# A change to a kernel

A Trainium2 kernel in raw Bass. Each change is traced through the code before it is run; then its result is given, and at the end why.

## The inputs

From the reference program:

~~~python
kernel_name = 'mk_gnn_preln_d2_gnn_r8_45eb65'
~~~

The reference program's inputs, by name, type and shape:

~~~text
x: float32 [12500, 64]
src: int32 [200000]
dst: int32 [200000]
edge_attr_64: float32 [200000, 64]
L0_gnn_W1l: float32 [64, 64]
L0_gnn_W1r: float32 [64, 64]
L0_gnn_b1: float32 [64]
L0_gnn_W2l: float32 [64, 64]
L0_gnn_W2r: float32 [64, 64]
L0_gnn_b2: float32 [64]
L1_gnn_W1: float32 [192, 64]
L1_gnn_b1: float32 [64]
L1_gnn_W2: float32 [64, 64]
L1_gnn_b2: float32 [64]
~~~

## The kernel

This version passes the check below. Parts that the changes do not touch are left out, as marked.

~~~python
from contextlib import ExitStack
import concourse.bass as bass
from concourse import mybir
P = 128
N = 12500
E = 200000
D = 64
D1 = D + 1
BT = 30
BE = BT * P
NB = -(-E // BE)
FULL = E // BE
REST = E - FULL * BE
W = P
W_SHIFT = 7
WINDOWS = N // W + 1
ROWS = WINDOWS * W
LAST = N - (WINDOWS - 1) * W
GW = 7
GROUPS = WINDOWS // GW
SW = 2 * W
SW_SHIFT = 8
SRC_WINDOWS = -(-N // SW)
GU = 7
NG = SRC_WINDOWS // GU
SLOTS = SRC_WINDOWS * P
RING_ROWS = SLOTS + BE
# ... lines 28 to 30 left out
ET = 6
ES = BT // ET
SUB = ET * P
REST_P = REST // ET
# ... lines 35 to 38 left out
PT = 10
# ... lines 40 to 45 left out
EARLY, ROUND, ROUNDS, STARTED = 10, 5, 8, 3
LONG = (ROUND + 1) * NG
NORMAL, FIRST_EARLY, RB = NB - EARLY, FULL - EARLY, ROUND
# ... lines 49 to 51 left out
EARLY_ROWS = 3
# ... lines 53 to 57 left out
AX = mybir.AxisListType.X
F32 = mybir.dt.float32
BF16 = mybir.dt.bfloat16
I32 = mybir.dt.int32
# ... lines 62 to 65 left out
class Own:
    def __init__(self, nc, own, name):
        self.nc, self.own, self.name, self.all = nc, own, name, []
    def tmp(self, s, shape, dt=F32):
        return self.own.enter_context(self.nc.sbuf_tensor(f"{self.name}_{s}", shape, dt))
    def psum(self, s, shape, dt=F32):
        return self.own.enter_context(self.nc.psum_tensor(f"{self.name}_{s}", shape, dt))
# ... lines 73 to 78 left out
    def sems(self, *names):
        return [self.sem(s) for s in names]
# ... lines 81 to 89 left out
def link(eng, ins, sem, value):
    ins.then_inc(sem, 1)
    eng.wait_ge(sem, value)
MANY = 1 << 20
# ... lines 94 to 103 left out
def wide(v, n, shape):
    return v.unsqueeze(n).to_broadcast(shape)
# ... lines 106 to 111 left out
def norm_vector(dve, k, s, part_ready, between=None):
    n = WINDOWS // s.parts
    for i in range(s.parts):
        part = slice(i * n, (i + 1) * n)
        part_ready(i, part)
        link(dve, dve.tensor_reduce(s.sum[:, part], k.x[:, part, :], AX, ALU.add), s.step, i + 1)
        dve.scalar_tensor_tensor(k.centred[:, part, :], wide(s.sum[:, part], 2, [P, n, D]), -1.0 / D, k.x[:, part, :],
                                 ALU.mult, ALU.add).then_inc(s.centred, 1)
    if between is not None:
        between()
    for i in range(s.parts):
        part = slice(i * n, (i + 1) * n)
        dve.wait_ge(s.squared, i + 1)
        last = dve.tensor_reduce(s.var[:, part], s.square[:, part, :], AX, ALU.add)
    link(dve, last, s.step, s.parts + 1)
    dve.tensor_scalar(s.var[:], s.var[:], 1.0 / D, EPS, ALU.mult, ALU.add).then_inc(s.var_ready, 1)
# ... lines 128 to 142 left out
class Norm:
    def __init__(self, k, o):
# ... lines 145 to 147 left out
        self.step, self.centred, self.squared, self.var_ready, self.root_ready = o.sems("step", "centred", "squared", "var_ready", "root_ready")
def constants(nc, ctx, k):
    def sb(name, shape, dt=F32):
        return ctx.enter_context(nc.sbuf_tensor(name, shape, dt))
    def dram(name, shape, dt=F32):
        return nc.dram_tensor(name, shape, dt).ap()
# ... lines 154 to 157 left out
    k.ident = sb("ident", [P, P])
    k.ident_b = sb("ident_b", [P, P], BF16)
    k.before_b, k.ones_b = sb("before_b", [P, P], BF16), sb("ones_b", [P, P], BF16)
    k.iota = sb("iota", [P, SW])
    k.iota_b, k.nodes_b = sb("iota_b", [P, P], BF16), sb("nodes_b", [P, SW], BF16)
    k.later_tile = sb("later_tile", [P, 2 * BT], BF16)
    k.part_no = sb("part_no", [P, 1])
    k.node_of = sb("node_of", [P, 2])
    k.spare_row = sb("spare_row", [P, BT])
    k.conv_w = dram("conv_w", [2, D, 2 * D])
# ... lines 168 to 175 stand in the diff
    k.slot_src = sb("slot_src", [P, NB, SRC_WINDOWS], BF16)
    k.slot_dst = sb("slot_dst", [P, NB, SRC_WINDOWS], BF16)
    k.x = sb("x", [P, WINDOWS, D])
    k.rstd = sb("rstd", [P, WINDOWS])
    k.inv_count = sb("inv_count", [P, WINDOWS])
    k.acc = sb("acc", [P, WINDOWS + 2, D1])
    k.parts = sb("parts", [P, WINDOWS, PARTS, D], BF16)
    k.parts_table = dram("parts_table", [ROWS, PARTS * D], BF16)
    k.ids = dram("ids", [2, NB, BE], I32)
    k.b_table = dram("b_table", [ROWS + SW, PARTS * D], BF16)
    k.slot_rows = dram("slot_rows", [NB, SLOTS], BF16)
    k.dst_rows = dram("dst_rows", [NB, BE], BF16)
# ... lines 188 to 193 stand in the diff
        o = Own(nc, own, "setup")
        norm_own = Own(nc, own, "norm0")
        norm = Norm(k, norm_own)
        spare = k.parts[0:NB].rearrange("q w i d -> q (w i d)").bitcast(F32)
        ids = [spare[:, 0:BE].bitcast(I32), k.acc[0:NB].rearrange("q w d -> q (w d)")[:, 0:BE].bitcast(I32)]
        ids_f = [k.acc[0:NB].rearrange("q w d -> q (w d)")[:, 0:BE], spare[:, BE:2 * BE]]
        d_rows = o.tmp("d_rows", [NB, BT, P], BF16)
        dst_f, src_i, window_i = o.tmp("dst_f", [P, NB, BT])[:], o.tmp("src_i", [P, NB, BT], I32), o.tmp("window_i", [P, NB, BT], I32)
        zeros, w_rows = o.tmp("zeros", [P, 2, PARTS * D], BF16), o.tmp("w_rows", [D, 4, D])
        conv_w = o.tmp("conv_w", [D, 2, 2 * D])
        ones = o.tmp("ones", [P, P])
# ... lines 205 to 211 stand in the diff
        tile_groups = [(t, min(t + AT, BT)) for t in range(0, BT, AT)]
        half = len(tile_groups)
        pieces = ((0,), (1, 2), (3, 4), (5, 6))
        x_landed = several(len(pieces), o.sem, "x_landed")
        ids_landed, ids_stored = ([o.sem(f"{s}_{what}") for s in ("src", "dst")] for what in ("landed", "stored"))
        cleared, ids_cleared, x_cleared, masks, w_landed, dst_float, src_float, relative, ids_turned, ids_kept = o.sems(
            "cleared", "ids_cleared", "x_cleared", "masks", "w_landed", "dst_float", "src_float", "relative", "ids_turned", "ids_kept")
        blocks_made, blocks_stored, offset_landed, row_landed, zeros_stored, w_turned, step, d_rows_made, d_rows_stored = o.sems(
            "blocks_made", "blocks_stored", "offset_landed", "row_landed", "zeros_stored", "w_turned", "step", "d_rows_made", "d_rows_stored")
        conv_w_kept, conv_w_stored = o.sems("conv_w_kept", "conv_w_stored")
# ... lines 222 to 225 left out
        def _(sp):
            most = NB // 16 * 16
            def load_ids(name, to, landed):
                for part in (slice(0, most), slice(most, FULL)):
                    sp.dma_start(to[part], io[name][part.start * BE:part.stop * BE].rearrange("(q e) -> q e", e=BE)).then_inc(landed, 16)
                sp.dma_start(to[FULL:NB, 0:REST], io[name][FULL * BE:E].rearrange("(q e) -> q e", q=1)).then_inc(landed, 16)
            def store(to, of, stored):
                for part in (slice(0, most), slice(most, FULL), slice(FULL, NB)):
                    sp.dma_start(to[part], of[part]).then_inc(stored, 16)
# ... lines 235 to 238 left out
            x = windows_of_rows(io["x"][0:(WINDOWS - 1) * W, :])
# ... lines 240 to 242 left out
            sp.dma_start(k.x[0:LAST, WINDOWS - 1, :], io["x"][(WINDOWS - 1) * W:N, :]).then_inc(x_landed[-1], 16)
            load_ids("src", ids[0], ids_landed[0])
            for i in (1, 0):
                sp.wait_ge(ids_landed[i], 16 * 3)
                store(k.ids[i], ids[i], ids_stored[i])
            sp.wait_ge(blocks_made, 1)
# ... lines 249 to 264 stand in the diff
                sp.wait_ge(stored, 16 * 3)
        @block.scalar
        def _(act):
            for i, name in enumerate(("L0_gnn_W1l", "L0_gnn_W1r", "L0_gnn_W2l", "L0_gnn_W2r")):
                act.dma_start(w_rows[:, i, :], io[name]).then_inc(w_landed, 16)
            w1 = io["L1_gnn_W1"]
            for to, name in ((k.conv_b[0], "L0_gnn_b1"), (k.conv_b[1], "L0_gnn_b2"), (k.edge_b1, "L1_gnn_b1")):
                act.dma_start(to[:], io[name].rearrange("(a d) -> a d", a=1).to_broadcast([P, D])).then_inc(w_landed, 16)
# ... lines 273 to 275 left out
            act.dma_start(windows_of_rows(k.b_table[ROWS:ROWS + SW, :]), zeros[:]).then_inc(zeros_stored, 16)
            def keep_ids(i):
                for g in range(i * half, (i + 1) * half):
                    t0, t1 = tile_groups[g % half]
                    to = (dst_f, src_i)[g // half]
                    act.wait_ge(ids_turned, g + 1)
                    act.copy(to.rearrange("p b t -> p t b")[:, t0:t1, :] if g < half else to[:].rearrange("p b t -> p t b")[:, t0:t1, :],
# ... lines 283 to 285 left out
            act.wait_ge(zeros_stored, 16)
            act.wait_ge(w_landed, 16 * 9)
        @block.gpsimd
        def _(pool):
# ... lines 290 to 293 left out
            pool.iota(k.spare_row[:], [[P, BT]], base=SLOTS, channel_multiplier=1, allow_small_or_imprecise_dtypes=True).then_inc(masks, 1)
            pool.wait_ge(cleared, 1)
            pool.affine_select(out=k.ident[:], in_=k.ident[:], pattern=[[-1, P]], compare_op=ALU.not_equal, fill=1.0,
                               base=0, channel_multiplier=1).then_inc(masks, 1)
            pool.affine_select(out=ones[:], in_=ones[:], pattern=[[1, P]], compare_op=ALU.is_gt, fill=0.0,
                               base=0, channel_multiplier=-1).then_inc(masks, 1)
# ... lines 300 to 304 left out
            for j in range(ES):
                last = pool.tensor_scalar(d_rows[:, j * ET:(j + 1) * ET, :], ids_f[1][:, j * SUB:(j + 1) * SUB].rearrange("q (p t) -> q t p", t=ET),
                                          beyond_f[:, j:j + 1], None, ALU.subtract)
            last.then_inc(d_rows_made, 1)
        @block.tensor
        def _(pe):
            pe.wait_ge(masks, 3)
# ... lines 312 to 328 left out
        def _(dve):
            dve.memset(ids[1][32:NB, REST:], N).then_inc(ids_cleared, 1)
            dve.memset(ids[0][32:NB, REST:], NONE * SW).then_inc(ids_cleared, 1)
# ... lines 332 to 343 left out
            link(dve, dve.tensor_reduce(lowest_f[:], dst.rearrange("q (j e) -> q j e", j=ES), AX, ALU.min), step, 2)
            link(dve, dve.tensor_reduce(least_f[:], lowest_f[:], AX, ALU.min), step, 3)
            dve.tensor_scalar(beyond_f[:], lowest_f[:], least_f[:, 0:1], None, ALU.subtract)
            dve.tensor_scalar(dst, dst, least_f[:, 0:1], 1.0, ALU.subtract, ALU.add).then_inc(relative, 1)
            dve.tensor_copy(lowest[:], lowest_f[:])
# ... lines 349 to 355 stand in the diff
                        dve.wait_ge(x_landed[j], 32 if j == len(pieces) - 1 else 16)
            def keep_weights():
                dve.wait_ge(w_turned, 1)
                dve.tensor_copy(conv_w[:].rearrange("d i c -> d (i c)"), w_ps[:, 0:4, :].rearrange("i s o -> i (s o)")).then_inc(conv_w_kept, 1)
                for to, mask in ((k.ident_b, k.ident), (k.before_b, ones)):
                    dve.tensor_copy(to[:], mask[:])
                dve.tensor_copy(k.iota_b[:], k.iota[:, 0:P])
                dve.tensor_scalar(k.nodes_b[:], k.iota[:], 1.0, None, ALU.add)
# ... lines 364 to 379 stand in the diff
        self.attr = edge_attr[0:FULL * BE, :].rearrange("(p t) d -> p t d", t=ET)
        self.loaded, self.tiles = 0, 0
    def load(self, eng, upto):
        while self.loaded < min(upto, EARLY_LAST):
            if self.loaded >= EARLY_BUFS:
                self.wait_chunk(eng, self.loaded - EARLY_BUFS)
            self.load_to(eng, self.loaded, self.rows[self.loaded % EARLY_BUFS])
            self.loaded += 1
    def load_to(self, eng, c, rows):
        at = (ES * FIRST_EARLY + c) * P
        eng.dma_start(rows[:], self.attr[at:at + P]).then_inc(self.k.early_landed[c % EARLY_BUFS], 16)
    def wait_chunk(self, eng, c):
        eng.wait_ge(self.k.early_scattered[c % EARLY_BUFS], 16 * ET * (c // EARLY_BUFS + 1))
    def send(self, pool, c, t, rows, index):
        if t == 0:
            pool.wait_ge(self.k.early_landed[c % EARLY_BUFS], 16 * (c // EARLY_BUFS + 1))
        pool.indirect_dma_start(self.k.early_sorted, bass.IndirectOffsetOnAxis(ap=index, axis=0),
                                rows[:, t, :], None).then_inc(self.k.early_scattered[c % EARLY_BUFS], 16)
    def scatter(self, pool, tiles):
        for at in range(self.tiles, min(self.tiles + tiles, EARLY_LAST * ET)):
            self.send(pool, at // ET, at % ET, self.rows[at // ET % EARLY_BUFS], self.index[:, at:at + 1])
# ... lines 401 to 404 left out
class EarlyTables:
    def __init__(self, nc, own, k):
# ... lines 407 to 411 left out
        self.index_made, self.turned, self.kept, self.stored = o.sems("index_made", "turned", "kept", "stored")
# ... lines 413 to 418 left out
    def turn(self, pe):
        for i, (e0, e1) in enumerate(self.pairs):
            of = self.k.slot_dst[:, FIRST_EARLY + e0:FIRST_EARLY + e1, :].rearrange("p e w -> p (e w)")
# ... lines 422 to 429 left out
    def store(self, sp):
        sp.wait_ge(self.kept, 1)
        for i, (e0, e1) in enumerate(self.pairs):
            sp.dma_start(self.k.early_dst[e0:e1].rearrange("e (w p) -> (e w) p", p=P), self.dst_rows[0:(e1 - e0) * SRC_WINDOWS, i, :]).then_inc(self.stored, 16)
class Bias:
    def __init__(self, o, k, row):
        self.k, self.row = k, row
        self.bias, self.some, self.masked = o.tmp("bias", [P, D]), o.tmp("some", [P, WINDOWS]), o.tmp("masked", [P, GROUPS, GW, D])
        self.counted, self.landed, self.spread, self.added = o.sems("bias_counted", "bias_landed", "bias_spread", "bias_added")
    def count(self, dve):
        dve.tensor_scalar(self.some[:], self.k.acc[:, 0:WINDOWS, D], 1.0, None, ALU.min).then_inc(self.counted, 1)
    def add(self, pool):
        pool.dma_start(self.bias[:], self.row.rearrange("(a d) -> a d", a=1).to_broadcast([P, D])).then_inc(self.landed, 16)
# ... lines 443 to 445 left out
        for g in range(GROUPS):
            pool.tensor_tensor(self.masked[:, g], wide(self.bias[:], 1, shape), wide(self.some[:, g * GW:(g + 1) * GW], 2, shape), ALU.mult).then_inc(self.spread, 1)
            pool.wait_ge(self.spread, g + 1)
            at = self.k.x[:, g * GW:(g + 1) * GW, :]
            pool.tensor_tensor(at, at, self.masked[:, g], ALU.add).then_inc(self.added, 1)
def project(nc, k, name, weights, feed, relu, table, keep, steps=False, out=None, resident=False, early=0, tables=False, bias_of=None):
    with ExitStack() as own:
        o = Own(nc, own, name)
        cols = max(part.stop for part, _ in weights)
        turns = GW // 2 + 1
        stage, h_t = pair(o.tmp, "stage", [P, 2 * turns, D]), pair(o.tmp, "h_t", [P, turns, P])
        both_w, w_landed = o.tmp("both_w", [P, 2, cols]), o.sem("w_landed")
# ... lines 458 to 462 left out
        staged, turned, h_t_ready, product, kept = o.sems("staged", "turned", "h_t_ready", "product", "kept")
        first_ready, second_ready, rows_ready = o.sems("first_ready", "second_ready", "rows_ready") if split else (None, None, None)
        step = o.sem("step") if steps else None
        bias = Bias(o, k, bias_of) if bias_of is not None else None
        tables = EarlyTables(nc, own, k) if tables else None
        stored = pair(o.sem, "stored") if table is not None or not resident else None
# ... lines 469 to 471 left out
        last = GROUPS - 1
# ... lines 473 to 486 left out
        def _(dve):
# ... lines 488 to 491 left out
            def take(g, h, used, n):
                if not split:
                    dve.wait_ge(product, g + 1)
                    if bias is not None:
                        dve.wait_ge(bias.added, g + 1)
                    if n >= 2:
                        dve.wait_ge(stored[h], 16 * used)
                    keep(dve, rows_ps[h][:, 0:GW, 0:cols], g, rows[h], step).then_inc(kept, 1)
# ... lines 500 to 502 left out
                keep(dve, rows_ps[h][:, 0:GW, D:cols], g, None, step).then_inc(kept, 1)
# ... lines 504 to 576 left out
        def _(sp):
            to = windows_of_rows(out[0:(WINDOWS - 1) * W, :] if out is not None else table[0:ROWS, :])
# ... lines 579 to 610 left out
class Sorting:
    def __init__(self, k, o):
# ... lines 613 to 621 left out
        self.row = o.tmp("slot_row", [SRC_WINDOWS, P], BF16)
        self.count_ps, self.rank_ps, self.slot_ps = o.psum("count_ps", [P, 512]), o.psum("rank_ps", [P, 512]), o.psum("slot_ps", [P, 512])
        self.row_ps = o.psum("row_ps", [P, 1024], BF16)
        self.numbered, self.member_made, self.planes_made, self.counted, self.earlier_kept, self.ranked, self.ranks_kept, self.chosen_made = o.sems(
            "numbered", "member_made", "planes_made", "counted", "earlier_kept", "ranked", "ranks_kept", "chosen_made")
        self.rank_taken, self.rank_kept, self.rank_spread, self.hot_made, self.scattered, self.slots_taken, self.row_turned, self.row_made = o.sems(
            "rank_taken", "rank_kept", "rank_spread", "slot_hot_made", "scattered", "slots_taken", "row_turned", "row_made")
        self.tables_made, self.row_stored, self.missed_summed, self.step = o.sems("tables_made", "row_stored", "missed_summed", "sort_step")
    def spread_numbers(self, act, c, h, n):
        if n >= 2:
            wait_alone(act, self.planes_made, c - 1)
        act.copy(self.number[h][:].rearrange("p i t q -> p (i t) q"),
                 wide(self.k.numbers[:, bass.ds(c, 1)].rearrange("p c i t -> p (c i t)"), 2, [P, 3 * BT, QUAD])).then_inc(self.numbered, 1)
    def members(self, dve, c, h, n):
        shape = [P, BT, SRC_COLS // QUAD, QUAD]
        dve.wait_ge(self.numbered, c + 1)
        dve.tensor_tensor(self.member[:].rearrange("p t (n q) -> p t n q", q=QUAD), wide(quads(self.k.iota_b[:, 0:SRC_COLS]), 1, shape),
                          wide(self.number[h][:, 0], 2, shape), ALU.is_equal).then_inc(self.member_made, 1)
# ... lines 640 to 662 left out
    def prefix(self, pe, c, n, j):
# ... lines 664 to 670 left out
        to = self.rank_ps[:, 0:PT * SRC_WINDOWS].rearrange("p (t w) -> p t w", w=SRC_WINDOWS)
# ... lines 672 to 680 left out
    def choose(self, dve, c, n):
        dve.wait_ge(self.ranks_kept, PIECES * c + PIECES)
        dve.tensor_tensor(self.ranks[:], self.ranks[:], self.member[:, :, 0:SRC_WINDOWS], ALU.mult).then_inc(self.chosen_made, 1)
# ... lines 684 to 688 left out
    def keep_rank(self, act, c):
        wait_alone(act, self.rank_taken, c + 1)
        act.copy(self.rank_of[:, bass.ds(c, 1), :].rearrange("p c t -> p (c t)"), self.rank[:]).then_inc(self.rank_kept, 1)
    def spread_rank(self, dve, c):
        dve.wait_ge(self.rank_taken, c + 1)
        dve.tensor_copy(self.rank_quads[:], wide(self.rank[:], 2, [P, BT, QUAD])).then_inc(self.rank_spread, 1)
    def slots(self, dve, c, n, j):
# ... lines 696 to 700 left out
        dve.tensor_tensor(self.hot[:, j * PT:(j + 1) * PT, :].rearrange("p t (n q) -> p t n q", q=QUAD), wide(quads(self.k.iota_b[:]), 1, shape),
                          wide(self.rank_quads[:, j * PT:(j + 1) * PT, :], 2, shape), ALU.is_equal).then_inc(self.hot_made, 1)
    def scatter(self, pe, c, n, j):
# ... lines 704 to 708 left out
        to = self.slot_ps[:, 0:2 * SRC_WINDOWS].rearrange("p (i w) -> p i w", i=2)
# ... lines 710 to 718 left out
    def take_slots(self, act, c, n):
# ... lines 720 to 725 left out
        act.copy(k.slot_dst[:, bass.ds(c, 1), :].rearrange("p c w -> p (c w)"), self.slot_ps[:, SRC_WINDOWS:2 * SRC_WINDOWS]).then_inc(self.slots_taken, 1)
    def take_row(self, act, c, n):
# ... lines 728 to 730 left out
        act.copy(self.row[:], self.row_ps[0:SRC_WINDOWS, 0:P]).then_inc(self.row_made, 1)
    def store_row(self, sp, c):
        sp.wait_ge(self.row_made, c + 1)
        sp.dma_start(self.k.slot_rows[bass.ds(c, 1), :].rearrange("c (w p) -> (c w) p", p=P), self.row[:]).then_inc(self.row_stored, 16)
# ... lines 735 to 740 left out
        for i, part in enumerate((slice(0, n), slice(n, NB))):
# ... lines 742 to 746 left out
    def count_missed(self, dve):
# ... lines 748 to 752 left out
        dve.tensor_scalar(self.k.extra[:], self.rank_ps[0:1, 0:1], float(NB * BE - E), None, ALU.subtract)
    def sum_missed(self, pe):
        pe.wait_ge(self.ranks_kept, PIECES * NB)
        pe.wait_ge(self.step, 10)
        pe.matmul(self.rank_ps[0:1, 0:1], self.missed[:], self.k.iota[:, 1:2], start=True, stop=True).then_inc(self.missed_summed, 1)
def conv(nc, k, name, sorting):
    with ExitStack() as own:
        o = Own(nc, own, name)
        cols = D1 if sorting else D
        fetched = [1 + g % 2 if sorting else 1 for g in range(NG)]
        steps = [[(u, min(u + 2, GU - n)) for u in range(0, GU - n, 2)] for n in fetched]
        ns = len(steps[0])
        bs, cut, banks, bufs, most = NG * ns, 8, 2 if sorting else 3, 3, (GU - min(fetched)) * P
        assert all(len(s) == ns for s in steps) and 2 * bs % banks == 0 and bs % bufs == 0
        s = Sorting(k, o) if sorting else None
        home = (0, 1, 2, 0, 1, 2, 1) if sorting else (0, 1, 2, 3, 0, 1, 2)
        hot_t, hot_d = several(max(home) + 1, o.tmp, "hot_t", [P, 2, most], BF16), several(max(home) + 1, o.tmp, "hot_d", [P, GU, SW], BF16)
        lane = home if sorting else tuple(range(NG))
        since, since_row = ([min(n for n in range(1, NG + 1) if of[g - n] == of[g]) for g in range(NG)] for of in (home, lane))
# ... lines 772 to 778 stand in the diff
        rows_ps, sums = several(banks, o.psum, "rows_ps", [P, 512]), pair(o.psum, "sums", [P, 512])
        got, index = [o.tmp(f"got{g}", [P, n, PARTS * D + 2], BF16) for g, n in enumerate(fetched)], pair(o.tmp, "index", [P, NG, FETCHED], U32)
        got_landed, done = k.got_landed, 0 if sorting else NB
        index_made, rows_numbered = o.sems("index_made", "rows_numbered")
        if sorting:
            row_no = o.tmp("row_no", [P, NG, FETCHED])
        else:
# ... lines 786 to 795 stand in the diff
        def in_turn(eng, first, second):
            for b in range(-ahead, 1):
                first(b, b % 2, b)
                if b < 0:
# ... lines 800 to 805 left out
            with eng.Fori(1, pairs) as i:
# ... lines 807 to 810 left out
                second(b, b % 2, MANY)
                if b + 1 < NB:
                    first(b + 1, (b + 1) % 2, MANY)
        def sorts(b, lag):
# ... lines 815 to 829 stand in the diff
                sp.dma_start(to.rearrange("p (n c) -> p n c", c=ZE), wide(zero[:], 1, [P, n, ZE])).then_inc(zeros_stored, 16)
# ... lines 831 to 852 stand in the diff
            if sorting:
                pool.wait_ge(s.planes_made, 1)
            pool.memset(k.acc[:], 0.0).then_inc(acc_cleared, 1)
            def number_rows(b, h, n):
                if n >= 2:
                    wait_alone(pool, reduced, NG * (b - 1))
                wait_alone(pool, s.slots_taken, b + 1)
                units = k.slot_src[:, bass.ds(b, 1), :].rearrange("p b (g u) -> p (b g) u", u=GU)[:, :, GU - FETCHED:GU]
# ... lines 861 to 863 left out
            def fetch(b, h, n):
                if sorting:
                    number_rows(b, h, n)
                wait_alone(pool, index_made, b + 1)
                for g in range(NG):
                    if n >= 1:
                        wait_alone(pool, reduced, NG * (b - 1) + g + 1)
                    for f in range(fetched[g]):
                        at = FETCHED - fetched[g] + f
                        pool.indirect_dma_start(got[g][:, f, 0:PARTS * D], None, k.parts_table, bass.IndirectOffsetOnAxis(ap=index[h][:, g, at:at + 1], axis=0)).then_inc(got_landed[g], 16)
            pool.wait_ge(begun, 1)
# ... lines 875 to 889 left out
        def _(pe):
            def expand(b, h, n, i):
                g, (u0, u1) = i // ns, steps[i // ns][i % ns]
                if i % ns == 0:
                    pe.wait_ge(hot_t_made, NG * b + g + 1)
                if n >= 1 or i >= 2:
                    pe.wait_ge(copied, bs * b + i - 1)
# ... lines 897 to 901 left out
                mm.then_inc(expanded, 1)
            def reduce(b, h, n, i):
                g, (u0, u1) = i // ns, steps[i // ns][i % ns]
                if i % ns == 0:
                    pe.wait_ge(hot_d_made, NG * b + g + 1)
                if i == 0 and n >= 2:
                    pe.wait_ge(summed, b - 1)
# ... lines 909 to 911 left out
                    here += [(GU - fetched[g] + f, got[g][:, f, 0:wide_cols]) for f in range(fetched[g])]
                for u, row in here:
                    for v in range(2):
                        mm = pe.matmul(sums[h][:, v * wide_cols:(v + 1) * wide_cols], hot_d[home[g]][:, u, v * P:(v + 1) * P], row,
# ... lines 916 to 929 stand in the diff
                        expand(b, h, n, i)
                        if i < 2 and n >= 1:
                            reduce(b - 1, 1 - h, n if n == MANY else n - 1, bs - 2 + i)
                        if i >= 2:
# ... lines 934 to 936 left out
                        if i == 5 and sorts(b, 2):
                            s.count(pe, b + 2, n if n == MANY else n + 2)
                        if i == 6 and sorts(b, 2):
# ... lines 940 to 947 stand in the diff
                            s.scatter(pe, b + 1, n + 1, j)
                    s.count(pe, b + 2, n + 2)
                    s.prefix(pe, b + 2, n + 2, 0)
                    if sorts(b, 1):
                        s.turn(pe, b + 1, n + 1)
            def second(b, h, n):
                c, m = b + 2, n if n == MANY else n + 2
                for i in range(cut, bs):
# ... lines 956 to 960 left out
                    if i in (cut, cut + 2):
                        s.prefix(pe, c, m, 1 + (i - cut) // 2)
            in_turn(pe, first, second)
# ... lines 964 to 970 stand in the diff
        def _(act):
            def copy_rows(b, h, i):
                n = steps[i // ns][i % ns][1] - steps[i // ns][i % ns][0]
                act.wait_ge(expanded, bs * b + i + 1)
                act.copy(rows[i % bufs][:, 0:n, 0:PARTS * D], rows_ps[(bs * h + i) % banks][:, 0:n * PARTS * D].rearrange("p (u d) -> p u d", u=n)).then_inc(copied, 1)
            def take_dst(b, h, n):
                if sorting:
                    wait_alone(act, s.slots_taken, b + 1)
                if n >= 2:
                    wait_alone(act, hot_d_made, NG * b - NG)
                act.copy(dst_of[h][:], wide(k.slot_dst[:, bass.ds(b, 1), :].rearrange("p b w -> p (b w)"), 2, [P, SRC_WINDOWS, QUAD])).then_inc(dst_ready, 1)
                if not sorting:
                    if n == 0:
                        act.wait_ge(rows_numbered, 1)
                    if n >= 2:
                        wait_alone(act, reduced, NG * (b - 1))
                    act.copy(index[h][:], row_of[:, bass.ds(b, 1)].rearrange("p b g f -> p (b g) f")).then_inc(index_made, 1)
            if not sorting:
                take_dst(0, 0, 0)
            def first(b, h, n):
                for i in range(cut):
# ... lines 992 to 1014 left out
            if sorting:
                s.spread_numbers(act, 0, 0, 0)
                act.copy(s.tile_rows[:], wide(k.ident_b[0:BT, 0:BT], 2, [BT, BT, P])).then_inc(s.tables_made, 1)
            act.wait_ge(begun, 1)
            in_turn(act, first, second)
        @block.vector
        def _(dve):
            for r in rows + got:
                last = dve.memset(r[:], 1.0)
            last.then_inc(begun, 1)
            def make_hot(b, h, n, g):
# ... lines 1026 to 1028 left out
                if n >= 1 or g >= since[g]:
                    dve.wait_ge(expanded, ns * (number + 1 - since[g]))
                for v in range(2):
                    last = dve.tensor_scalar(hot_t[hot][:, v, 0:n_cols], slot_row[lane[g]][:, 0:n_cols], k.node_of[:, v:v + 1], None, ALU.is_equal)
                last.then_inc(hot_t_made, 1)
                if g == 0:
                    dve.wait_ge(dst_ready, b + 1)
                if n >= 1 or g >= since[g]:
                    dve.wait_ge(reduced, number + 1 - since[g])
# ... lines 1038 to 1044 stand in the diff
                dve.tensor_reduce(block_sum[:, :, 0:D], both[:, :, 0:PARTS * D].rearrange("p v (i d) -> p v d i", i=PARTS), AX, ALU.add).then_inc(summed, 1)
            def add(b, n):
# ... lines 1047 to 1057 stand in the diff
                at = slice(0, 2) if isinstance(b, int) else bass.ds(2 * b - 2, 4)
                m = 2 if isinstance(b, int) else 4
                dve.tensor_tensor(k.x[:, at, :], k.x[:, at, :], wide(k.conv_b[1][:], 1, [P, m, D]), ALU.add)
            def first(b, h, n):
# ... lines 1062 to 1072 left out
            def second(b, h, n):
                m = n if n == MANY else n + 2
                for g in range(3, NG):
                    if n >= 0:
# ... lines 1077 to 1083 stand in the diff
                    if g == 5 and sorts(b, 2):
                        s.choose(dve, b + 2, m)
                    if g == 6 and sorts(b, 2):
                        s.sum_chosen(dve, b + 2, m)
                    if g == 5 and sorting and isinstance(b, int) and b == NB - 2:
                        s.put_places(dve)
                if not isinstance(b, int) or b + 1 in range(NB):
# ... lines 1091 to 1095 left out
            if not sorting:
                link(dve, dve.tensor_copy(nodes_ps[:, 0:SW // 2], k.nodes_b[:].bitcast(F32)), nodes_kept, 1)
                units = k.slot_src[:].rearrange("p b (g u) -> p b g u", u=GU)[:, :, :, GU - FETCHED:GU]
                dve.tensor_tensor(row_of[:], units, wide(k.first_row[:], 1, [P, NB, NG, FETCHED]), ALU.add).then_inc(rows_numbered, 1)
# ... lines 1100 to 1117 left out
    def __init__(self, part, next_part, group, turned, number=None):
        self.part, self.next_part, self.turned, self.number = part, next_part, turned, number
        self.ahead, self.now, self.one_back, self.two_back, self.before = (group(d) for d in (1, 0, -1, -2, -NG))
# ... lines 1121 to 1123 left out
def sum_edges(nc, k, edge_attr):
    with ExitStack() as own:
# ... lines 1126 to 1144 left out
        attr_landed, dst_landed, b_landed, scattered = (several(ES, o.sem, s) for s in ("attr_landed", "dst_landed", "b_landed", "scattered"))
        edges_landed, row_landed, early_dst_landed = (several(n, o.sem, s) for n, s in ((NG, "edges_landed"), (NG, "row_landed"), (EARLY_ROWS, "early_dst_landed")))
        turned, attr_ready, hot_b_made, product, rows_ready, index_made = o.sems("turned", "attr_ready", "hot_b_made", "product", "rows_ready", "index_made")
        split, a_first, a_second, src_ready, rest_landed, nodes_kept = o.sems("split", "a_first", "a_second", "src_ready", "rest_landed", "nodes_kept")
        hot_t_made, expanded, totaled, first_made, left_made, second_made, third_made, summed, added = o.sems(
            "hot_t_made", "expanded", "totaled", "first_made", "left_made", "second_made", "third_made", "summed", "added")
        scalars_made, distant, other_made = o.sems("scalars_made", "distant", "other_made")
        early_turned, early_ready, early_used, early_hot_made, early_hot_used, early_b_landed = o.sems(
# ... lines 1153 to 1199 left out
        def _(sp):
            last = edge_attr[FULL * BE:FULL * BE + REST_P * ET, :].rearrange("(p t) d -> p (t d)", t=ET)
            rest = edge_attr[FULL * BE + REST_P * ET:E, :].rearrange("(p t) d -> p (t d)", p=1)
            most = REST_P // 16 * 16
            def load(part):
                b, j = part.b, part.j
                again = not isinstance(b, int) or b >= 2 or b == 1 and j == 0
                at = NB - 1 if isinstance(b, int) and b == 0 else b - 1
                before = Part(b - 1, j, None)
                if again:
                    sp.wait_ge(turned, before.q + 1)
                if isinstance(b, int) and b == 0:
                    sp.dma_start(attr[j][REST_P:REST_P + 1, 0:REST_T * D], rest).then_inc(rest_landed, 16)
                    sp.dma_start(attr[j][most:REST_P, :], last[most:REST_P, :]).then_inc(rest_landed, 16)
                    sp.wait_ge(rest_landed, 32)
                    sp.dma_start(attr[j][0:most, :], last[0:most, :]).then_inc(attr_landed[j], 16)
                else:
                    sp.dma_start(attr[j][:], edge_attr[0:FULL * BE, :].rearrange("(p t) d -> p (t d)", t=ET)[bass.ds((ES * at + j) * P, P), :]).then_inc(attr_landed[j], 16)
                if again:
                    sp.wait_ge(product, before.q + 1)
                least = sp.value_load(k.block_row[0:1, bass.ds(ES * at + (NB + j), 1)], min_val=0, max_val=N)
                sp.dma_start(b_win[j][:], k.b_table[bass.ds(least, P), :]).then_inc(b_landed[j], 16)
                if again:
                    sp.wait_ge(hot_b_made, before.q + 1)
                sp.dma_start(dst_row[j][:], k.dst_rows[bass.ds(at, 1), j * ET * P:(j + 1) * ET * P].to_broadcast([P, ET * P])).then_inc(dst_landed[j], 16)
            def early_row(e, g):
                sp.dma_start(early_dst[g % EARLY_ROWS][:], k.early_dst[bass.ds(e, 1), g * GU * P:(g + 1) * GU * P].to_broadcast([P, GU * P])).then_inc(early_dst_landed[g % EARLY_ROWS], 16)
            def take(group, before):
# ... lines 1228 to 1237 left out
                if g == 0 and group.early and not (isinstance(group.index, int) and group.index == 0):
                    sp.wait_ge(expanded, group.number + 1 - 2 * NG + NG)
                sp.wait_ge(hot_t_made, made)
                sp.wait_ge(other_made, made)
                sp.dma_start(slot_row[r][:], k.slot_rows[bass.ds(block_of(group), 1), g * GU * P:(g + 1) * GU * P].to_broadcast([P, GU * P])).then_inc(row_landed[r], 16)
# ... lines 1243 to 1246 left out
                if group.early:
                    of = k.early_sorted[bass.ds(RING_ROWS * group.index, SLOTS), :]
                else:
                    of = k.sorted[group.ring * RING_ROWS:group.ring * RING_ROWS + SLOTS, :]
# ... lines 1251 to 1256 left out
                if group.early and g == 0:
                    least = sp.value_load(k.block_row[0:1, bass.ds(group.index + ((1 + ES) * NB + FIRST_EARLY), 1)], min_val=0, max_val=N)
# ... lines 1259 to 1285 left out
        def _(pe):
# ... lines 1287 to 1296 left out
            def products(part):
                q, j = part.q, part.j
                to = home_of_part[j]
# ... lines 1300 to 1344 left out
            def sum_up(group):
                at = home[group.r]
                pe.wait_ge(third_made, group.number + 1 + NG + 1)
                for w in range(2 * GU):
# ... lines 1349 to 1351 left out
                    to = sums[half][:, (w % GU) * D1:(w % GU + 1) * D1]
# ... lines 1353 to 1554 left out
def add_missed(nc, k, name, io, table, cols, edges):
    with ExitStack() as own:
        o = Own(nc, own, name)
        half, per_bank = SRC_WINDOWS, GU
        src_i, dst_i, key = (o.tmp(s, [P, BT], I32) for s in ("src_i", "dst_i", "key"))
# ... lines 1560 to 1563 left out
        attr_t, rest, row = o.tmp("attr_t", [D, P]), o.tmp("rest", [P, D]), o.tmp("row", [P, D1])
# ... lines 1565 to 1570 left out
        turned, attr_ready, attr_product, spread_made, product, cleared, added, counted, step = o.sems(
# ... lines 1572 to 1622 left out
        def _(dve):
            with missing(dve):
# ... lines 1625 to 1629 left out
                with dve.Fori(0, 2) as part:
                    for bank in banks:
                        last = dve.memset(bank[:], 0.0)
                    last.then_inc(cleared, 1)
                    with dve.Fori(0, NB) as b:
# ... lines 1635 to 1642 left out
                        of = src_i if edges else dst_i
# ... lines 1644 to 1672 left out
                    for i, bank in enumerate(banks):
                        to = k.acc[:, bass.ds(part * half + i * per_bank, per_bank), 0:cols]
                        last = dve.tensor_tensor(to, to, bank[:, 0:per_bank * cols].rearrange("p (w d) -> p w d", d=cols), ALU.add)
# ... lines 1676 to 1702 left out
def program(nc, io, out):
    k = Core()
    shape = [P, GW, D]
    with ExitStack() as ctx:
# ... lines 1707 to 1724 left out
        with ExitStack() as own:
# ... lines 1726 to 1734 left out
            index = own.enter_context(nc.sbuf_tensor("early_index", [P, EARLY * BT], U32))
# ... lines 1736 to 1764 left out
~~~

## The check

Each version is built for the chip and then run in the instruction-level simulator with its race detector on. The run must end, and the outputs must be finite and agree with the reference within bounds. A version can fail by a data race, a semaphore race, a deadlock, NaN or inf, wrong values, a read of memory that it has not written, or a refusal by the build. The simulator fills memory that was never written with NaN and refuses most reads of bytes that still belong to an earlier tile. The race detector takes semaphore waits and drains, with what follows from them, as order. Queue order serves between TensorE's matmuls and transposes, except in the row-tile case below; on another engine it does not order a compute instruction's write after an earlier compute instruction's read, whatever the distance. It also counts as data races, when nothing orders them, two engines on one PSUM bank and 32-partition quadrant, reads included; two matmuls from different row tiles of one tiling mode into one bank and quadrant; and two Pool instructions in which different Q7 cores both read or both write the same 16 partitions, the cores being counted from each operand's start partition. A wait on an engine's compute instruction covers its earlier compute instructions. Most reads of SBUF or PSUM bytes last written under another tensor's name are refused, padding included.

## Change 1, to the kernel above

~~~diff
--- before.py
+++ after.py
@@ -168,8 +168,7 @@
     k.conv_b = [sb(f"conv{i}_b", [P, D]) for i in (1, 2)]
     k.edge_attr_w = sb("edge_attr_w", [P, 2, D])
     k.edge_b1 = sb("edge_b1", [P, D])
-    k.shift_to = sb("shift_to", [P, NB])
-    k.block_row = sb("block_row", [1, (2 + ES) * NB], I32)
+    k.block_row = sb("block_row", [1, (3 + ES) * NB], I32)
     k.extra = sb("extra", [1, 1], I32)
     k.first_row = sb("first_row", [P, NG, FETCHED])
     k.place = sb("place", [P, NB, BT], U16)
@@ -188,6 +187,7 @@
     k.blocks, k.pieces = dram("blocks", [3, NB], I32), dram("pieces", [2, NB * ES], I32)
     k.sorted, k.early_sorted = dram("sorted_edges", [RB * RING_ROWS, D]), dram("early_sorted", [EARLY * RING_ROWS, D])
     k.early_dst = dram("early_dst", [EARLY, SLOTS], BF16)
+    k.block_sums = dram("block_sums", [NB * 3 * W, D1])
     k.early_landed, k.early_scattered = several(EARLY_BUFS, sem, "early_landed"), several(EARLY_BUFS, sem, "early_scattered")
 def setup(nc, k, io):
     with ExitStack() as own:
@@ -205,7 +205,7 @@
         least_f, lowest_f, beyond_f = o.tmp("least_f", [NB, 1]), o.tmp("lowest_f", [NB, ES]), o.tmp("beyond_f", [NB, ES])
         least, first, offset = (o.tmp(s, [NB, 1], I32) for s in ("least", "first", "offset"))
         lowest, beyond = (o.tmp(s, [NB, ES], I32) for s in ("lowest", "beyond"))
-        offset_i, reach_i = o.tmp("offset_i", [P, NB], I32), o.tmp("reach_i", [P, NB, ES], I32)
+        reach_i = o.tmp("reach_i", [P, NB, ES], I32)
         reach = o.tmp("reach", [P, NB, ES])
         w_ps = o.psum("w_ps", [D, 8, D])
         ids_ps = pair(o.psum, "ids_ps", [P, AT, NB])
@@ -249,16 +249,16 @@
             for to, v in ((k.blocks[0], first), (k.blocks[1], offset), (k.blocks[2], least), (k.pieces[0], lowest), (k.pieces[1], beyond)):
                 sp.dma_start(to.rearrange("(q a) -> q a", q=NB), v[:]).then_inc(blocks_stored, 16)
             sp.wait_ge(blocks_stored, 16 * 5)
-            sp.dma_start(offset_i[:], k.blocks[1:2, :].to_broadcast([P, NB])).then_inc(offset_landed, 16)
             sp.dma_start(reach_i[:].rearrange("p b j -> p (b j)"), k.pieces[1:2, :].to_broadcast([P, NB * ES])).then_inc(offset_landed, 16)
             sp.dma_start(k.block_row[:, 0:NB], k.blocks[0:1, :]).then_inc(row_landed, 16)
             sp.dma_start(k.block_row[:, NB:(1 + ES) * NB], k.pieces[0:1, :]).then_inc(row_landed, 16)
-            sp.dma_start(k.block_row[:, (1 + ES) * NB:], k.blocks[2:3, :]).then_inc(row_landed, 16)
+            sp.dma_start(k.block_row[:, (1 + ES) * NB:(2 + ES) * NB], k.blocks[2:3, :]).then_inc(row_landed, 16)
+            sp.dma_start(k.block_row[:, (2 + ES) * NB:], k.blocks[1:2, :]).then_inc(row_landed, 16)
             sp.wait_ge(conv_w_kept, 1)
             sp.dma_start(k.conv_w.rearrange("i d c -> d i c"), conv_w[:]).then_inc(conv_w_stored, 16)
             sp.wait_ge(d_rows_made, 1)
             store(k.dst_rows, d_rows[:].rearrange("q t p -> q (t p)"), d_rows_stored)
-            sp.wait_ge(row_landed, 48)
+            sp.wait_ge(row_landed, 64)
             sp.wait_ge(d_rows_stored, 16 * 3)
             sp.wait_ge(conv_w_stored, 16)
             for stored in ids_stored:
@@ -349,7 +349,9 @@
             dve.tensor_scalar(beyond[:], lowest_f[:], least_f[:, 0:1], None, ALU.subtract)
             link(dve, dve.tensor_copy(least[:], least_f[:]), step, 4)
             dve.tensor_scalar(first[:], least[:], W_SHIFT, None, ALU.arith_shift_right)
-            dve.tensor_scalar(offset[:], least[:], W - 1, None, ALU.bitwise_and).then_inc(blocks_made, 1)
+            link(dve, dve.tensor_scalar(offset[:], least[:], W - 1, None, ALU.bitwise_and), step, 5)
+            dve.wait_ge(masks, 3)
+            dve.scalar_tensor_tensor(offset[:], k.part_no[0:NB, :], float(3 * W), offset[:], ALU.mult, ALU.add).then_inc(blocks_made, 1)
             def part_ready(i, part):
                 for j, piece in enumerate(pieces):
                     if i == piece[0]:
@@ -364,16 +366,15 @@
             norm_vector(dve, k, norm, part_ready, keep_weights)
             dve.wait_ge(ids_kept, half)
             dve.tensor_copy(k.dst_no, dst_f)
-            dve.wait_ge(offset_landed, 32)
-            link(dve, dve.tensor_scalar(reach[:], reach_i[:], float(W), float(SW), ALU.add, ALU.min), step, 5)
+            dve.wait_ge(offset_landed, 16)
+            link(dve, dve.tensor_scalar(reach[:], reach_i[:], float(W), float(SW), ALU.add, ALU.min), step, 6)
             to = dst_f.rearrange("p b (j t) -> p (b j) t", j=ES)
-            link(dve, dve.tensor_tensor(to, to, wide(reach[:].rearrange("p b j -> p (b j)"), 2, [P, NB * ES, ET]), ALU.is_gt), step, 6)
+            link(dve, dve.tensor_tensor(to, to, wide(reach[:].rearrange("p b j -> p (b j)"), 2, [P, NB * ES, ET]), ALU.is_gt), step, 7)
             dve.wait_ge(ids_kept, 2 * half)
-            link(dve, dve.tensor_scalar(window_i[:], src_i[:], SW_SHIFT, None, ALU.arith_shift_right), step, 7)
+            link(dve, dve.tensor_scalar(window_i[:], src_i[:], SW_SHIFT, None, ALU.arith_shift_right), step, 8)
             dve.scalar_tensor_tensor(k.src_window, dst_f, float(NONE), window_i[:], ALU.mult, ALU.add)
-            link(dve, dve.tensor_scalar(src_i[:], src_i[:], SW - 1, None, ALU.bitwise_and), step, 8)
+            link(dve, dve.tensor_scalar(src_i[:], src_i[:], SW - 1, None, ALU.bitwise_and), step, 9)
             dve.tensor_scalar(k.src_no, src_i[:], 1, None, ALU.add)
-            dve.tensor_scalar(k.shift_to[:], offset_i[:], k.part_no[:, 0:1], None, ALU.add)
 class Early:
     def __init__(self, k, rows, index, edge_attr):
         self.k, self.rows, self.index = k, rows, index
@@ -772,7 +773,7 @@
         slot_row = several(max(lane) + 1, o.tmp, "slot_row", [P, most], BF16)
         rows = several(bufs, o.tmp, "rows", [P, 2, PARTS * D + 2], BF16)
         dst_of = pair(o.tmp, "dst_of", [P, SRC_WINDOWS, QUAD], BF16)
-        block_sum, moved_to = o.tmp("block_sum", [P, 2, D1]), o.tmp("moved_to", [P, SW])
+        block_sum, moved = o.tmp("block_sum", [P, 2, cols]), o.tmp("moved", [P, 3, cols])
         zero = o.tmp("zero", [P, ZE if sorting else ZC])
         zero_made, zeros_stored = o.sems("zero_made", "zeros_stored")
         wide_cols = PARTS * D + (1 if sorting else 0)
@@ -786,10 +787,9 @@
             row_of = o.tmp("row_of", [P, NB, NG, FETCHED])
             nodes_kept = o.sem("nodes_kept")
             nodes_ps = o.psum("nodes_ps", [P, 512])
-        moved_ps = s.slot_ps[:, 256:512] if sorting else o.psum("moved_ps", [P, 512])[:, 256:512]
         landed = several(NG, o.sem, "landed")
-        begun, acc_cleared, hot_t_made, hot_d_made, expanded, copied, reduced, summed, dst_ready, moved, added = o.sems(
-            "begun", "acc_cleared", "hot_t_made", "hot_d_made", "expanded", "copied", "reduced", "summed", "dst_ready", "moved", "added")
+        begun, acc_cleared, hot_t_made, hot_d_made, expanded, copied, reduced, summed, dst_ready, sums_stored, sums_landed, added = o.sems(
+            "begun", "acc_cleared", "hot_t_made", "hot_d_made", "expanded", "copied", "reduced", "summed", "dst_ready", "sums_stored", "sums_landed", "added")
         own.callback(o.clear)
         block = own.enter_context(nc.Block())
         ahead = 2 if sorting else 0
@@ -815,15 +815,32 @@
             return sorting and (not isinstance(b, int) or 0 <= b + lag < NB)
         @block.sync
         def _(sp):
+            move_at, last = (NG - 1, 0) if sorting else (3, 1)
+            def store_sums(b):
+                row = sp.value_load(k.block_row[0:1, bass.ds(b + (2 + ES) * NB, 1)], min_val=0, max_val=3 * W * NB - SW)
+                sp.wait_ge(summed, b + 1)
+                sp.dma_start(k.block_sums[bass.ds(row, SW), 0:cols].rearrange("(v p) d -> p v d", v=2), block_sum[:]).then_inc(sums_stored, 16)
+            def load_sums(b, n):
+                stored = 16 * (b + 1)
+                if not isinstance(b, int):
+                    stored = sp.to_reg(stored)
+                if n >= 1:
+                    sp.wait_ge(added, b)
+                sp.wait_ge(sums_stored, stored)
+                sp.dma_start(moved[:], k.block_sums[bass.ds(3 * W * b, 3 * W), 0:cols].rearrange("(v p) d -> p v d", v=3)).then_inc(sums_landed, 16)
             def load(b, n):
                 if sorting:
                     s.store_row(sp, b)
                     sp.wait_ge(s.row_stored, 16 * (b + 1))
                 for g in range(NG):
+                    if g == move_at and n > last:
+                        store_sums(b - 1 - last)
                     if n >= 1 or g >= since_row[g]:
                         sp.wait_ge(hot_t_made, NG * b + g - since_row[g] + 1)
                     n_cols = (GU - fetched[g]) * P
                     sp.dma_start(slot_row[lane[g]][:, 0:n_cols], k.slot_rows[bass.ds(b, 1), g * GU * P:g * GU * P + n_cols].to_broadcast([P, n_cols])).then_inc(landed[g], 16)
+                    if g == NG - 1 and n > last:
+                        load_sums(b - 1 - last, n if n == MANY else n - 1 - last)
             def clear_early(e):
                 to = k.early_sorted[bass.ds(RING_ROWS * e, SLOTS), :].rearrange("(p r) d -> p (r d)", p=P)
                 n = SLOTS // P * D // ZE
@@ -831,22 +848,30 @@
             load(0, 0)
             sp.wait_ge(zero_made, 1)
             if sorting:
-                with sp.Fori(1, 1 + EARLY) as b:
+                to = k.block_sums.rearrange("(p n) d -> p n d", p=P)
+                sp.dma_start(to, wide(zero[:, 0:D1], 1, [P, NB * 3 * W // P, D1])).then_inc(zeros_stored, 16)
+                sp.wait_ge(zeros_stored, 16)
+                load(1, 1)
+                clear_early(0)
+                with sp.Fori(2, 1 + EARLY) as b:
                     load(b, MANY)
                     clear_early(b - 1)
                 with sp.Fori(1 + EARLY, NB) as b:
                     load(b, MANY)
-                sp.wait_ge(zeros_stored, 16 * EARLY)
+                sp.wait_ge(zeros_stored, 16 * (1 + EARLY))
             else:
                 to = k.sorted.rearrange("(p r) d -> p (r d)", p=P)
                 pieces = RB * RING_ROWS * D // P // ZC
                 for b in range(1, NB):
-                    load(b, MANY)
+                    load(b, b)
                     if b <= pieces:
                         sp.dma_start(to[:, (b - 1) * ZC:b * ZC], zero[:]).then_inc(zeros_stored, 16)
                     if b >= 3:
                         k.early.load(sp, BETWEEN + 2 + EACH * b // ET)
                 sp.wait_ge(zeros_stored, 16 * pieces)
+            for b in range(NB - 1 - last, NB):
+                store_sums(b)
+                load_sums(b, MANY)
         @block.gpsimd
         def _(pool):
             pool.memset(zero[:], 0.0).then_inc(zero_made, 1)
@@ -916,14 +941,6 @@
                                        start=(i == 0 and u == 0 and v == 0), stop=(i == bs - 1 and u == GU - 1), skip_group_check=True)
                 if i % ns == ns - 1:
                     mm.then_inc(reduced, 1)
-            def move(b, n):
-                pe.wait_ge(summed, b + 1)
-                if n >= 1:
-                    pe.wait_ge(added, b)
-                to = [moved_ps[:, v * cols:(v + 2) * cols] for v in range(2)]
-                of = block_sum[:, :, 0:cols]
-                pe.matmul(to[0].rearrange("p (v d) -> p v d", v=2), moved_to[:, 0:P], of, start=True, stop=False, skip_group_check=True)
-                pe.matmul(to[1].rearrange("p (v d) -> p v d", v=2), moved_to[:, P:SW], of, start=False, stop=True, skip_group_check=True).then_inc(moved, 1)
             def first(b, h, n):
                 if n >= 0:
                     for i in range(cut):
@@ -940,8 +957,6 @@
                             s.prefix(pe, b + 2, n if n == MANY else n + 2, 0)
                         if i == 7 and sorts(b, 1):
                             s.turn(pe, b + 1, n if n == MANY else n + 1)
-                        if i == cut - 1 and n >= 1:
-                            move(b - 1, n if n == MANY else n - 1)
                 else:
                     for j in range(PIECES):
                         if sorts(b, 1):
@@ -964,7 +979,6 @@
             for i in (bs - 2, bs - 1):
                 pe.wait_ge(copied, bs * (NB - 1) + i + 1)
                 reduce(NB - 1, (NB - 1) % 2, MANY, i)
-            move(NB - 1, MANY)
             if sorting:
                 s.sum_missed(pe)
         @block.scalar
@@ -1038,7 +1052,8 @@
                 same_number(dve, hot_d[hot], k.nodes_b[:] if sorting else nodes_ps[:, 0:SW // 2].bitcast(BF16), dst_of[h], g).then_inc(hot_d_made, 1)
             def take(b, h, n):
                 dve.wait_ge(reduced, NG * b + NG)
-                dve.tensor_scalar(moved_to[:], k.iota[:], k.shift_to[:, bass.ds(b, 1)], None, ALU.is_equal)
+                if n >= 1:
+                    dve.wait_ge(sums_stored, 16 * b)
                 both = sums[h][:, 0:2 * wide_cols].rearrange("p (v d) -> p v d", v=2)
                 if sorting:
                     dve.tensor_copy(block_sum[:, :, D:D1], both[:, :, PARTS * D:])
@@ -1047,11 +1062,11 @@
                 at = dve.value_load(k.block_row[0:1, bass.ds(b, 1)], min_val=0, max_val=WINDOWS - 1)
                 if n == 0:
                     dve.wait_ge(acc_cleared, 1)
-                dve.wait_ge(moved, b + 1)
+                dve.wait_ge(sums_landed, 16 * (b + 1))
                 if n >= 1:
                     dve.wait_ge(added, b)
                 part = k.acc[:, bass.ds(at, 3), 0:cols]
-                dve.tensor_tensor(part, part, moved_ps[:, 0:3 * cols].rearrange("p (v d) -> p v d", v=3), ALU.add).then_inc(added, 1)
+                dve.tensor_tensor(part, part, moved[:], ALU.add).then_inc(added, 1)
             def add_bias(b, h):
                 if isinstance(b, int) and b > 0 or h:
                     return
@@ -1077,7 +1092,7 @@
                         make_hot(b, h, n, g)
                     if g in (3, 4) and sorts(b, 2):
                         s.plane(dve, b + 2, h, m, g - 3)
-                    if g == 4 and n >= 1:
+                    if g == NG - 1 and n >= 1:
                         add(b - 1, n if n == MANY else n - 1)
                     if g == 4 and not sorting:
                         add_bias(b, h)
~~~

### Trace

1. Hunks in order.
- `shift_to` goes; `block_row` grows to `(3 + ES) * NB` int32.
- New DRAM `block_sums`, `[NB * 3 * W, D1]`.
- Setup drops `offset_i`. A fourth `block_row` DMA carries `blocks[1]`, `row_landed` becomes 64 and `offset_landed` 16.
- `offset` gains `3 * W * part_no` after a `masks` wait; `step` numbers move up by one.
- conv: `moved_to` becomes SBUF `moved [P, 3, cols]`, and `block_sum` is `cols` wide.
- `moved_ps` and semaphore `moved` go; `sums_stored` and `sums_landed` come.
- sp gains `store_sums`, `load_sums`, a zero fill, peeled trips and a tail.
- PE `move` and its calls go; `take` waits `sums_stored`.
- `add` waits `sums_landed`, reads `moved`, and goes from g == 4 to `g == NG - 1`.

2. Constants: NB = 53, FULL = 52, W = 128, SW = 256, SRC_WINDOWS = 49, NG = 7, WINDOWS = 98.

3. Setup arithmetic. `link(... bitwise_and ..., step, 5)` orders the first write of `offset` before `scalar_tensor_tensor(offset[:], k.part_no[0:NB, :], float(3 * W), offset[:], ...)`. The operands are fp32 [53,1] and int32 [53,1], both at partition 0. The Trainium skill says VectorE computes in fp32, with integers exact below 2^24; the largest value is 52·384+127 = 20095. The same instruction form with fp32 and int32 inputs stands at `k.src_window`. Each element is read and written in place. Legal and exact.

4. Is `part_no` written before that read? Its write lies in left-out lines. The printed Pool lines increment `masks` on the `spare_row` iota and the two `affine_select`s, and PE waits for the same value 3. A wait on Pool's instruction covers its earlier ones, so an initialisation ahead of those is covered. Could the wait be circular? Pool needs only `cleared`, whose increment is in no printed DVE line after this point. Nothing printed makes `masks` depend on `blocks_made`.

5. Setup counts. Four `row_landed` DMAs give 64, and the wait is 64. One `offset_landed` DMA gives 16, and the wait is 16. Steps run 2, 3, 4, 5, then 6, 7, 8, 9, one increment each. `block_row` columns: 0..52, 53..370, 371..423, 424..476; size (3+6)·53 = 477. The later reader `(1 + ES) * NB + FIRST_EARLY` still lands in the `least` part. Consistent.

6. Addresses. `store_sums(b)` loads `block_row[b + 424]` = 384b + offset. For b = 52 that is at most 20095 against `max_val` 20352 − 256 = 20096. The 256 rows end at offset 127+255 = 382 within the block's 384, so blocks never overlap. `block_sum[p, v]` goes to row offset + 128v + p; `moved[p, v]` comes from row 128v + p, which is window `at + v`. That is the shift which the removed matmuls made by equality with offset + partition. The values agree.

7. Are the 128 rows outside the store written? `zero[:, 0:D1]` goes to `(p n) d`, with 53·384/128 = 159 rows per partition, and sp waits `zeros_stored` 16 before `load(1, 1)` reaches the first store. The width needs ZE ≥ 65; ZE's line is left out. In the second conv the same offsets apply, so the unwritten rows still hold zeros in columns 0:64, and the 256 are rewritten before each load. Count: 1 fill + clears 0, then 1..9 = 11; wait 16·11. Only one fill is in flight at the wait for 16.

8. First conv, deadlock question. `move_at` = 6, `last` = 0. `load(1, 1)`: rows 0..5 go out, then `store_sums(0)` waits `summed` 1, then row 6, then `load_sums(0, 0)` without an `added` wait. The call of `take` is in left-out lines; the old `add(b - 1)` at g == 4 needed PE's `move`, hence `summed`, so `take(b - 1)` precedes that point and needs no row past g = 4. `make_hot(b, ..., 6)` precedes `add` at g == 6; sp sends row 6 after `hot_t_made` 7b+5, that is g = 4. Then `load_sums(b - 1)` needs `added` b − 1, given in the previous trip. No cycle.

9. Middle trip b = 20: store 19 after `summed` 20; load 19 after `added` 19 and `sums_stored` 320; DVE's add(19) waits `sums_landed` 320. Tail: store(52), `sums_stored` 848, load(52), `sums_landed` 848. `take(52)` waits 832, met by store 51 in load(52).

10. Second conv: `move_at` = 3, `last` = 1, seven `slot_row` lanes, and row g of b waits for block b − 1's g. `load(2, 2)` stores and loads block 0; row 6 of b waits `hot_t_made` 7b, which `make_hot(b - 1, ..., 6)` gives before DVE stands at add(b − 2). `take(b - 1)` in block b waits for store b − 2, in load(b). Tail: blocks 51 and 52; add(51) waits 832 and gets it from the tail. `early.load` after load(b) can hold sp for Pool's scatters; DVE then still makes every hot of block b before stopping at add(b − 1), so `reduced` for block b − 1 can finish. The printed Pool waits are not on `added`. Closed as far as printed.

11. Data order. `block_sum`: store after `summed`, which covers the earlier `tensor_copy`; overwrite after `sums_stored` 16·b. `moved`: overwrite after `added` b; read after `sums_landed` 16(b+1). DRAM: load after its store's full increment. The Trainium skill says queue placement does not order two DMAs and the completion semaphore does; that is what stands here. At most one store and one load are in flight per semaphore, so neither wait can be met by mixed increments.

12. Waits lost with `move`. PE loses `summed` and `added`, but `reduce` keeps `pe.wait_ge(summed, b - 1)` for the sums banks. `sum_missed` keeps `ranks_kept` and `step`. `slot_ps` loses a writer and DVE's reads, so bank pairs only decrease. `moved_to` and its overwrite hazard are gone.

13. Space: 1024 bytes for `moved_to` become 780; `shift_to` and `offset_i` go. `value_load` on sp now repeats in an unrolled loop of 53; its register cost rests on the builder, not on a printed line.

14. Weighing: no fault found. The riskiest new access is the DMA into `moved` over DVE's previous read, closed by `sp.wait_ge(added, b)`, with `sp.wait_ge(sums_stored, stored)` closing the DRAM side. What remains is ZE's width, register use and the unseen place of `take`. The forecast is a pass.

Verdict before the run: it passes the check (chance of passing: 82 in 100).

### Result

The version passed the check.

## Why change 1 passed

A near version failed with a semaphore race:

~~~text
SemaphoreRace: SP (I-94) waits for semaphore $150 setup_row_landed >= 48, which can be met by SP (I-81) (incremented it to 16), SP (I-82) (incremented it to 32), SP (I-83) (incremented it to 48) and also by SP (I-82) (incremented it to 32), SP (I-83) (incremented it to 48), SP (I-84) (incremented it to 64): on hardware the wait may pass after either.
~~~

From that version to this one (the hunks that bear on the fault; 6 others are left out):

~~~diff
--- before.py
+++ after.py
@@ -259,5 +259,5 @@
             sp.wait_ge(d_rows_made, 1)
             store(k.dst_rows, d_rows[:].rearrange("q t p -> q (t p)"), d_rows_stored)
-            sp.wait_ge(row_landed, 48)
+            sp.wait_ge(row_landed, 64)
             sp.wait_ge(d_rows_stored, 16 * 3)
             sp.wait_ge(conv_w_stored, 16)
~~~

The change could most easily have broken at setup's end. `k.block_row` is now filled by four DMAs that all increment `row_landed`. `sp.wait_ge(row_landed, 64)` is the only printed wait for them, and later `value_load` calls turn those bytes into DRAM rows and `acc` windows.

Four increments of 16 make 64, so only the landing of all four meets the wait. The near version issued the same number of DMAs and kept `sp.wait_ge(row_landed, 48)`. Its message has SP (I-94) wait for 48, which I-81, I-82 and I-83 can meet, and I-82, I-83 and I-84 as well. One part of `block_row` could then still be in flight.

The rule is the message's: a wait that different increments can meet is a race. The Trainium skill's DMA page supports it for the chip: the completions of two DMAs through one queue are not ordered, and a count shared by DMAs in flight does not show which has landed. In the kernel before the change three DMAs made exactly 48.

The moved sums rest on `sp.wait_ge(sums_stored, stored)` before the load, `dve.wait_ge(sums_landed, 16 * (b + 1))` before the add, and `sp.wait_ge(added, b)` before `moved` is overwritten. The simulator's pass settles nothing about the chip.

The trace in hindsight. The forecast was right. Step 5 decided it: four `row_landed` DMAs against a wait for 64; step 11 closed the DRAM path.

Step 5 is false in "53..370, 371..423, 424..476; size (3+6)·53 = 477": `ES = BT // ET` is 5, so the parts are 53..317, 318..370 and 371..423, size 424. Step 6 is false in "`block_row[b + 424]`": the index is b + 371. Step 13 is false in "an unrolled loop of 53": `range(1, NB)` has 52 trips; 51 of them store and the tail stores two.

Steps 4, 7, 8 and 10 rested partly on left-out lines: the write of `part_no`, the value of ZE, the place of `take`, and Pool's other waits. The pass settles these doubts, and step 13's register use, for the simulated build.

To carry over. When a change adds a DMA to a group that shares one semaphore, and nothing orders its increment after the wait or after the group's other increments, check that the wait equals the sum of all the group's increments, since a smaller count can be met by different DMAs and leaves one unproven.
